# A change to a kernel

A Trainium2 kernel in raw Bass. Each change is traced through the code before it is run; then its result is given, and at the end why.

## The inputs

The reference program's inputs, by name, type and shape:

~~~text
x: float32 [128, 128, 128]
adj: float32 [128, 128, 128]
L0_gnn_W: float32 [128, 128]
L0_gnn_b: float32 [128]
L0_gnn_alpha: float32 [1]
L0_ffn_gamma: float32 [128]
L0_ffn_beta: float32 [128]
L0_ffn_Wr: float32 [128, 8]
L0_ffn_br: float32 [8]
L0_ffn_W1: float32 [8, 128, 256]
L0_ffn_b1: float32 [8, 256]
L0_ffn_W2: float32 [8, 256, 128]
L0_ffn_b2: float32 [8, 128]
~~~

## The kernel

This version passes the check below. Parts that the changes do not touch are left out, as marked.

~~~python
import math
from contextlib import ExitStack
import concourse.bass as bass
from concourse import mybir
F32 = mybir.dt.float32
F32R = mybir.dt.float32r
U32 = mybir.dt.uint32
ALU = mybir.AluOpType
ACT = mybir.ActivationFunctionType
AX = mybir.AxisListType
P = 128
T = 4
N = T * P
EPS = 1e-5
MIN_ALPHA = 1e-10
def after(group, n):
    half, parity = group
    return half + (parity + n) // 2, (parity + n) % 2
def number(group):
    return 2 * group[0] + group[1]
def build(nc, x, adj, W, b, alpha, gamma, beta, Wr, br, W1, b1, W2, b2, out):
    G = x.shape[0] // T
    E = W1.shape[0]
    C = W1.shape[2] // P
# ... lines 25 to 36 stand in the diff
    ctx = ExitStack()
    with ctx:
        def sb(name, shape, dt=F32):
            return ctx.enter_context(nc.sbuf_tensor(name, shape, dt))
        def ps(name, shape):
            return ctx.enter_context(nc.psum_tensor(name, shape, F32))
        def sem(name):
            return ctx.enter_context(nc.semaphore(name))
        gates_dram = nc.dram_tensor("gates_scratch", (2, E, T, P), F32, kind="Internal").ap()
        ident = sb("ident", [P, P])
        minus_half = sb("minus_half", [P, 2 * T])
        euler = sb("euler", [P, T])
        iota_e = sb("iota_e", [P, E])
        small_rows = sb("small_rows", [P, P])
        small_cols = sb("small_cols", [P, P])
        b1_col = small_cols[:, 0:K]
        b2_col = small_cols[:, K:K + E]
        gamma_col = small_cols[:, K + E:K + E + 1]
        beta_col = small_cols[:, K + E + 1:K + E + 2]
        W_sb = sb("W_sb", [P, P])
        WT = sb("WT", [P, P])
        bias_bc = sb("bias_bc", [P, P])
        br_bc = sb("br_bc", [P, E])
        alpha_bc = sb("alpha_bc", [P, 1])
        alpha_eff = sb("alpha_eff", [P, 1])
        Wr_sb = sb("Wr_sb", [P, E])
        w_raw = sb("w_raw", [P, K * P])
        W1_hi = sb("W1_hi", [P, K * P], F32R)
        W1_lo = sb("W1_lo", [P, K * P], F32R)
        W2_hi = sb("W2_hi", [P, K * P], F32R)
        W2_lo = sb("W2_lo", [P, K * P], F32R)
        xt = sb("xt", [P, 2, T, P])
# ... lines 69 to 78 stand in the diff
        a2T = sb("a2T", [P, N])
        hT = sb("hT", [P, N])
        xb = sb("xb", [P, T, P])
        x1 = sb("x1", [P, 2, T, P])
# ... lines 83 to 89 stand in the diff
        x_lo = sb("x_lo", [P, 2, N], F32R)
# ... lines 91 to 108 stand in the diff
        acc = sb("acc", [P, 2, N])
        out_sb = sb("out_sb", [P, 2, T, P])
        ps_h = [ps(f"ps_h{k}", [P, N]) for k in range(HB)]
        ps_y = [ps(f"ps_y{k}", [P, N]) for k in range(2)]
        ps_a = ps("ps_a", [P, N])
        ps_b = ps("ps_b", [P, N])
        small_loaded = sem("small_loaded")
        w1_loaded, w2_loaded = sem("w1_loaded"), sem("w2_loaded")
        x_loaded = [sem(f"x_loaded{k}") for k in range(2)]
        adj_loaded = [sem(f"adj_loaded{k}") for k in range(2)]
        zeroed, ident_ready, consts_ready = sem("zeroed"), sem("ident_ready"), sem("consts_ready")
        setup_ps, setup_sb = sem("setup_ps"), sem("setup_sb")
        w_hi_done, w_split = sem("w_hi_done"), sem("w_split")
# ... lines 122 to 139 stand in the diff
        hidden_ps, gelu_done = sem("hidden_ps"), sem("gelu_done")
        h_hi_ready, h_lo_ready = sem("h_hi_ready"), sem("h_lo_ready")
        y_ps, gated_ready, acc_ready = sem("y_ps"), sem("gated_ready"), sem("acc_ready")
        yT_ps, out_ready = sem("yT_ps"), sem("out_ready")
        stored = [sem(f"stored{k}") for k in range(2)]
        block = ctx.enter_context(nc.Block())
        def run(eng, start, body):
            start()
            body((0, 0))
            body((0, 1))
            with eng.Fori(1, G // 2 - 1) as half:
                body((half, 0))
                body((half, 1))
            body((G // 2 - 1, 0))
            body((G // 2 - 1, 1))
        @block.sync
        def _(sp):
            def load(g):
                p = g[1]
                if exists(after(g, -2)):
                    sp.wait_ge(xs_ready, count(1, after(g, -2), 1))
                    sp.wait_ge(a2_ready, count(1, after(g, -2), 1))
                    sp.wait_ge(xb_ready, count(1, after(g, -2), 1))
                sp.dma_start(xt[:, p], x_v[number(g)]).then_inc(x_loaded[p], 16)
                sp.dma_start(at[:, p], adj_v[number(g)]).then_inc(adj_loaded[p], 16)
            def spread_gates(g):
                p = g[1]
                sp.wait_ge(gatesT_ready, count(1, g, 1))
# ... lines 168 to 172 left out
                if exists(after(g, -2)):
                    sp.wait_ge(gated_ready, count(E, after(g, -2), E))
# ... lines 175 to 181 left out
            def start():
                load((0, 0))
                sp.dma_start(W_sb[:, :], W).then_inc(small_loaded, 16)
                sp.dma_start(bias_bc[:, :], b.partition_broadcast(P)).then_inc(small_loaded, 16)
                sp.dma_start(br_bc[:, :], br.partition_broadcast(P)).then_inc(small_loaded, 16)
                sp.dma_start(alpha_bc[:, :], alpha.partition_broadcast(P)).then_inc(small_loaded, 16)
                sp.dma_start(Wr_sb[:, :], Wr).then_inc(small_loaded, 16)
                sp.wait_ge(zeroed, 1)
                sp.dma_start(small_rows[0:K, :], b1.rearrange("e (c p) -> (e c) p", p=P)).then_inc(small_loaded, 16)
                sp.dma_start(small_rows[K:K + E, :], b2).then_inc(small_loaded, 16)
                sp.dma_start(small_rows[K + E:K + E + 1, :], gamma.partition_broadcast(1)).then_inc(small_loaded, 16)
                sp.dma_start(small_rows[K + E + 1:ROWS, :], beta.partition_broadcast(1)).then_inc(small_loaded, 16)
                sp.dma_start(w_raw[:, :].rearrange("p (e h) -> p e h", e=E),
# ... lines 195 to 197 left out
                sp.dma_start(w_raw[:, :].rearrange("p (k o) -> p k o", o=P),
# ... lines 199 to 206 left out
                    spread_gates(after(g, 1))
            run(sp, start, body)
            store((G // 2 - 1, 1))
            for p in range(2):
                sp.wait_ge(stored[p], 16 * (G // 2))
        SMALL_LOADS = 9 * 16
        @block.gpsimd
        def _(pool):
            def degree_pow(g):
                pool.wait_ge(pow_in_ready, count(1, g, 1))
                if exists(after(g, -2)):
                    pool.wait_ge(x1_ready, count(1, after(g, -2), 1))
                nc.gpsimd.tensor_tensor(pow_out[:, g[1], :], pow_in[:, :], minus_half[:, :], ALU.pow) \
                    .then_inc(pow_out_ready, 1)
                if exists(after(g, -1)):
# ... lines 222 to 229 stand in the diff
                if exists(after(g, -1)):
                    pool.wait_ge(x1_ready, count(1, after(g, -1), 1))
# ... lines 232 to 271 stand in the diff
                nc.gpsimd.memset(gates[:, :], 0.0)
                nc.gpsimd.memset(minus_half[:, :], -0.5)
                nc.gpsimd.memset(euler[:, :], math.e)
                nc.gpsimd.iota(iota_e[:, :], [[1, E]], base=0, channel_multiplier=0,
                               allow_small_or_imprecise_dtypes=True).then_inc(consts_ready, 1)
                pool.wait_ge(ident_ready, 1)
                nc.gpsimd.affine_select(out=ident[:, :], in_=ident[:, :], compare_op=ALU.not_equal, fill=1.0,
                                        base=0, pattern=[[-1, P]], channel_multiplier=1).then_inc(ident_ready, 1)
                pool.wait_ge(small_loaded, SMALL_LOADS)
                nc.gpsimd.tensor_scalar(alpha_eff[:, :], alpha_bc[:, :], MIN_ALPHA, None, ALU.max).then_inc(alpha_ready, 1)
                pool.wait_ge(alpha_ready, 1)
                pool.wait_ge(consts_ready, 1)
# ... lines 284 to 327 stand in the diff
                    act.wait_ge(conv_ps, count(1, after(g, -1), 1))
                nc.scalar.activation(hT[:, :], ps_b[:, :], ACT.Copy).then_inc(hT_ready, 1)
            def scale_xn(g):
                act.wait_ge(xcT_ps, count(1, g, 1))
                if exists(after(g, -1)):
                    act.wait_ge(logits_ps, count(1, after(g, -1), 1))
                    act.wait_ge(x_lo_ready, count(1, after(g, -1), 1))
                if exists(after(g, -2)):
                    act.wait_ge(hidden_ps, count(K, after(g, -2), K))
                nc.scalar.activation(x_hi[:, g[1], :], ps_a[:, :], ACT.Identity, bias=beta_col, scale=gamma_col) \
                    .then_inc(x_hi_ready, 1)
                nc.scalar.activation(xn[:, :], ps_a[:, :], ACT.Identity, bias=beta_col, scale=gamma_col) \
                    .then_inc(xn_ready, 1)
            def evacuate_gatesT(g):
                act.wait_ge(gatesT_ps, count(1, g, 1))
                if exists(after(g, -1)):
                    act.wait_ge(gates_stored, count(16, after(g, -1), 16))
                nc.scalar.activation(gatesT[:, :], ps_a[:, 0:P], ACT.Copy).then_inc(gatesT_ready, 1)
            def start():
                act.wait_ge(setup_ps, 1)
# ... lines 348 to 369 stand in the diff
            def split_weights(loaded, n, hi, lo):
                dve.wait_ge(loaded, 16)
                nc.vector.tensor_copy(hi[:, :], w_raw[:, :]).then_inc(w_hi_done, 1)
                dve.wait_ge(w_hi_done, n)
                nc.vector.tensor_tensor(lo[:, :], w_raw[:, :], hi[:, :].bitcast(F32), ALU.subtract).then_inc(w_split, 1)
            def front_stats(g):
                p = g[1]
                dve.wait_ge(x_loaded[p], 16 * g[0] + 16)
                for t in range(T):
                    last = nc.vector.bn_stats(x_stats[:, t, :], xt[:, p, t, :])
                last.then_inc(x_stats_ready, 1)
                dve.wait_ge(adj_loaded[p], 16 * g[0] + 16)
                dve.wait_ge(x_stats_ready, count(1, g, 1))
                nc.vector.reduce_sum(deg[:, :], at[:, p], AX.X).then_inc(deg_ready, 1)
                for t in range(T):
                    last = nc.vector.bn_aggr(x_mv[:, t, :], x_stats[:, t, :])
                last.then_inc(x_mv_ready, 1)
                dve.wait_ge(deg_ready, count(1, g, 1))
                if exists(after(g, -1)):
# ... lines 389 to 394 stand in the diff
                dve.wait_ge(scales_ready, count(1, g, 1))
                if exists(after(g, -1)):
                    dve.wait_ge(a2T_ps, count(1, after(g, -1), 1))
                for t in range(T):
# ... lines 399 to 410 stand in the diff
                if exists(after(g, -2)):
                    dve.wait_ge(out_ready, count(1, after(g, -2), 1))
                dve.wait_ge(conv_ps, count(1, g, 1))
                for t in range(T):
                    last = nc.vector.scalar_tensor_tensor(x1[:, p, t, :], ps_b[:, t * P:(t + 1) * P],
                                                          pow_out[:, p, T + t:T + t + 1], xb[:, t, :],
                                                          ALU.mult, ALU.add)
                last.then_inc(x1_ready, 1)
                dve.wait_ge(x1_ready, count(1, g, 1))
                for t in range(T):
                    last = nc.vector.bn_stats(x1_stats[:, t, :], x1[:, p, t, :])
                last.then_inc(x1_stats_ready, 1)
                dve.wait_ge(ident_ready, 2)
                dve.wait_ge(x1_stats_ready, count(1, g, 1))
                for t in range(T):
                    last = nc.vector.bn_aggr(x1_mv[:, t, :], x1_stats[:, t, :])
# ... lines 427 to 443 stand in the diff
                if exists(after(g, -2)):
                    dve.wait_ge(hidden_ps, count(K, after(g, -2), K))
                nc.vector.tensor_tensor(x_lo[:, g[1], :], xn[:, :], x_hi[:, g[1], :].bitcast(F32), ALU.subtract) \
                    .then_inc(x_lo_ready, 1)
            def top_two(g):
                dve.wait_ge(logits_ps, count(1, g, 1))
                nc.vector.tensor_tensor(logits[:, :, :], ps_b[:, 0:T * E].rearrange("p (t e) -> p t e", e=E),
                                        br_bc[:, None, :].broadcast_to([P, T, E]), ALU.add).then_inc(logits_ready, 1)
# ... lines 452 to 458 stand in the diff
                last.then_inc(top_v_ready, 1)
                dve.wait_ge(top_v_ready, count(1, g, 1))
                nc.vector.tensor_tensor(gap[:, :], top_v[:, :, 1], top_v[:, :, 0], ALU.subtract)
# ... lines 462 to 477 stand in the diff
                if e % PAIR == 0:
                    dve.wait_ge(gate_loaded[e // PAIR], count(16, g, 16))
                if e == 0:
                    to = acc[:, g[1], :]
                    if exists(after(g, -2)):
                        dve.wait_ge(yT_ps, count(1, after(g, -2), 1))
                else:
                    to = gated[:, e % 2, :]
                    if e > 2 or exists(after(g, -1)):
# ... lines 487 to 492 stand in the diff
                    dve.wait_ge(stored[g[1]], 16 * g[0])
                nc.vector.tensor_tensor(out_sb[:, g[1]], ps_a[:, :].rearrange("p (t f) -> p t f", t=T), x1[:, g[1]],
# ... lines 495 to 545 stand in the diff
                p = g[1]
                if e == 0:
                    pe.wait_ge(x_hi_ready, count(1, g, 1))
                    pe.wait_ge(x_lo_ready, count(1, g, 1))
                for c in range(C):
                    k = C * e + c
                    if k >= HB or exists(after(g, -1)):
                        pe.wait_ge(gelu_done, count(K, g, k - HB + 1))
                    w = slice(k * P, (k + 1) * P)
                    bank = ps_h[k % HB][:, :]
                    nc.tensor.matmul(bank, W1_hi[:, w], x_hi[:, p, :], start=True, stop=False)
                    nc.tensor.matmul(bank, W1_hi[:, w], x_lo[:, p, :], start=False, stop=False)
# ... lines 558 to 587 stand in the diff
                last.then_inc(hT_ps, 1)
            def project(g):
                pe.wait_ge(hT_ready, count(1, g, 1))
                for t in range(T):
                    c = slice(t * P, (t + 1) * P)
                    last = nc.tensor.matmul(ps_b[:, c], hT[:, c], WT[:, :], start=True, stop=True)
                last.then_inc(conv_ps, 1)
            def transpose_xc(g):
                pe.wait_ge(xc_ready, count(1, g, 1))
                for t in range(T):
                    last = nc.tensor.transpose(ps_a[:, t * P:(t + 1) * P], xc[:, t, :], ident[:, :])
                last.then_inc(xcT_ps, 1)
            def route(g):
                pe.wait_ge(xn_ready, count(1, g, 1))
                pe.wait_ge(x1_ready, count(1, g, 1))
                for t in range(T):
                    last = nc.tensor.matmul(ps_b[:, t * E:(t + 1) * E], xn[:, t * P:(t + 1) * P], Wr_sb[:, :],
                                            start=True, stop=True)
                last.then_inc(logits_ps, 1)
            def transpose_gates(g):
                pe.wait_ge(gates_ready, count(1, g, 1))
                pe.wait_ge(xn_ready, count(1, g, 1))
# ... lines 610 to 619 stand in the diff
                    last = nc.tensor.transpose(ps_a[:, c], acc[:, g[1], c], ident[:, :])
                last.then_inc(yT_ps, 1)
            def start():
                pe.wait_ge(ident_ready, 2)
                pe.wait_ge(small_loaded, SMALL_LOADS)
                nc.tensor.transpose(ps_a[:, 0:P], small_rows[:, :], ident[:, :])
                nc.tensor.transpose(ps_a[:, P:2 * P], W_sb[:, :], ident[:, :]).then_inc(setup_ps, 1)
                pe.wait_ge(setup_sb, 1)
                transpose_a2((0, 0))
                convolve((0, 0))
                project((0, 0))
# ... lines 631 to 663 stand in the diff
        'L0_ffn_W1', 'L0_ffn_b1', 'L0_ffn_W2', 'L0_ffn_b2']
def kernel(**inputs):
    import numpy as _np
    import concourse.bacc as _bacc
    from concourse import mybir as _mybir
    from concourse.bass_utils import run_bass_kernel_spmd as _run
    nc = _bacc.Bacc("TRN2", target_bir_lowering=False, num_devices=1)
    arrays, args = {}, []
    for name in _INS:
        a = _np.ascontiguousarray(inputs[name])
        arrays[f"in_{name}_dram"] = a
        args.append(nc.dram_tensor(f"in_{name}_dram", a.shape, _mybir.dt.from_np(a.dtype), kind="ExternalInput").ap())
    shape = inputs['x'].shape
    args.append(nc.dram_tensor("out_0_dram", shape, _mybir.dt.float32, kind="ExternalOutput").ap())
    build(nc, *args)
    r = _run(nc, [arrays], core_ids=[0])
    return r.results[0]["out_0_dram"]
~~~

## The check

Each version is built for the chip and then run in the instruction-level simulator with its race detector on. The run must end, and the outputs must be finite and agree with the reference within bounds. A version can fail by a data race, a semaphore race, a deadlock, NaN or inf, wrong values, a read of memory that it has not written, or a refusal by the build. The simulator fills memory that was never written with NaN and refuses most reads of bytes that still belong to an earlier tile.

## Change 1, to the kernel above

~~~diff
--- before.py
+++ after.py
@@ -25,12 +25,17 @@
     K = E * C
     ROWS = K + E + 2
     HB = 2 * C
+    FULL = (1, 4, 7)
+    SPLIT = [e for e in range(E) if e not in FULL]
+    S = len(SPLIT)
     PAIR = 2
     def exists(group):
         half, parity = group
         return not isinstance(half, int) or 0 <= 2 * half + parity < G
     def count(per_group, group, k):
         return per_group * number(group) + k
+    def split_count(group, e):
+        return count(S, group, SPLIT.index(e) + 1)
     x_v = x.rearrange("(g t) n f -> g n t f", t=T)
     adj_v = adj.rearrange("(g t) n m -> g n t m", t=T)
     out_v = out.rearrange("(g t) n f -> g n t f", t=T)
@@ -69,10 +74,12 @@
         at = sb("at", [P, 2, T, P])
         x_stats = sb("x_stats", [P, T, 6])
         x_mv = sb("x_mv", [P, T, 2])
+        neg_mean = sb("neg_mean", [P, T])
         deg = sb("deg", [P, T])
         pow_in = sb("pow_in", [P, 2 * T])
         pow_out = sb("pow_out", [P, 2, 2 * T])
         r_d = sb("r_d", [P, T])
+        neg_mean_r_d = sb("neg_mean_r_d", [P, T])
         alpha_deg = sb("alpha_deg", [P, T])
         xs = sb("xs", [P, T, P])
         a2 = sb("a2", [P, T, P])
@@ -83,7 +90,9 @@
         x1_stats = sb("x1_stats", [P, T, 6])
         x1_mv = sb("x1_mv", [P, T, 2])
         var2 = sb("var2", [P, T])
+        neg_mean2 = sb("neg_mean2", [P, T])
         s2 = sb("s2", [P, T])
+        neg_mean_s2 = sb("neg_mean_s2", [P, T])
         xc = sb("xc", [P, T, P])
         xn = sb("xn", [P, N])
         x_hi = sb("x_hi", [P, 2, N], F32R)
@@ -91,18 +100,16 @@
         logits = sb("logits", [P, T, E])
         top_v = sb("top_v", [P, T, 8])
         top_i = sb("top_i", [P, T, 8], U32)
-        top_f = sb("top_f", [P, T, 2])
         gap = sb("gap", [P, T])
         z = sb("z", [P, T])
         z1 = sb("z1", [P, T])
-        g1 = sb("g1", [P, T])
-        g2 = sb("g2", [P, T])
-        hot1 = sb("hot1", [P, T, E])
-        hot2 = sb("hot2", [P, T, E])
+        g12 = sb("g12", [P, T, 2])
+        hot = sb("hot", [P, T, 2, E])
+        hot_g = sb("hot_g", [P, T, 2, E])
         gates = sb("gates", [P, P])
         gatesT = sb("gatesT", [P, P])
         gate_bc = sb("gate_bc", [P, 2, E, N])
-        h32 = sb("h32", [P, 2, C, N])
+        h32 = sb("h32", [P, 4, C, N])
         h_hi = sb("h_hi", [P, 4, C, N], F32R)
         h_lo = sb("h_lo", [P, 4, C, N], F32R)
         gated = sb("gated", [P, 2, N])
@@ -122,18 +129,19 @@
         alpha_ready = sem("alpha_ready")
         x_stats_ready, x_mv_ready = sem("x_stats_ready"), sem("x_mv_ready")
         deg_ready, pow_in_ready, pow_out_ready = sem("deg_ready"), sem("pow_in_ready"), sem("pow_out_ready")
-        scales_ready = sem("scales_ready")
+        r_d_ready, scales_ready = sem("r_d_ready"), sem("scales_ready")
         xs_ready, a2_ready, xb_ready = sem("xs_ready"), sem("a2_ready"), sem("xb_ready")
         a2T_ps, a2T_ready = sem("a2T_ps"), sem("a2T_ready")
         hT_ps, hT_ready = sem("hT_ps"), sem("hT_ready")
         conv_ps, x1_ready = sem("conv_ps"), sem("x1_ready")
         x1_stats_ready, x1_mv_ready = sem("x1_stats_ready"), sem("x1_mv_ready")
+        s2_scale_ready = sem("s2_scale_ready")
         var2_ready, s2_ready, xc_ready = sem("var2_ready"), sem("s2_ready"), sem("xc_ready")
         xcT_ps, xn_ready, x_hi_ready, x_lo_ready = sem("xcT_ps"), sem("xn_ready"), sem("x_hi_ready"), sem("x_lo_ready")
         logits_ps, logits_ready = sem("logits_ps"), sem("logits_ready")
         top_v_ready, top_ready = sem("top_v_ready"), sem("top_ready")
         z_ready, z1_ready, g1_ready, g2_ready = sem("z_ready"), sem("z1_ready"), sem("g1_ready"), sem("g2_ready")
-        top_f_ready, hot_ready, gates_ready = sem("top_f_ready"), sem("hot_ready"), sem("gates_ready")
+        hot_ready, hot_g_ready, gates_ready = sem("hot_ready"), sem("hot_g_ready"), sem("gates_ready")
         gatesT_ps, gatesT_ready = sem("gatesT_ps"), sem("gatesT_ready")
         gates_stored = sem("gates_stored")
         gate_loaded = [sem(f"gate_loaded{k}") for k in range(E // PAIR)]
@@ -222,8 +230,11 @@
                     pool.wait_ge(xs_ready, count(1, after(g, -1), 1))
                     pool.wait_ge(a2_ready, count(1, after(g, -1), 1))
                 pool.wait_ge(pow_out_ready, count(1, g, 1))
-                nc.gpsimd.tensor_tensor(r_d[:, :], pow_out[:, g[1], 0:T], pow_out[:, g[1], T:2 * T], ALU.mult)
-                nc.gpsimd.tensor_scalar(alpha_deg[:, :], pow_in[:, T:2 * T], alpha_eff[:, 0:1], None, ALU.mult) \
+                nc.gpsimd.tensor_tensor(r_d[:, :], pow_out[:, g[1], 0:T], pow_out[:, g[1], T:2 * T], ALU.mult) \
+                    .then_inc(r_d_ready, 1)
+                nc.gpsimd.tensor_scalar(alpha_deg[:, :], pow_in[:, T:2 * T], alpha_eff[:, 0:1], None, ALU.mult)
+                pool.wait_ge(r_d_ready, count(1, g, 1))
+                nc.gpsimd.tensor_tensor(neg_mean_r_d[:, :], r_d[:, :], neg_mean[:, :], ALU.mult) \
                     .then_inc(scales_ready, 1)
             def add_bias(g):
                 pool.wait_ge(x_loaded[g[1]], 16 * g[0] + 16)
@@ -232,40 +243,30 @@
                 nc.gpsimd.tensor_tensor(xb[:, :, :], xt[:, g[1]], bias_bc[:, None, :].broadcast_to([P, T, P]), ALU.add) \
                     .then_inc(xb_ready, 1)
             def norm_pow(g):
+                if exists(after(g, -1)):
+                    pool.wait_ge(xc_ready, count(1, after(g, -1), 1))
                 pool.wait_ge(var2_ready, count(1, g, 1))
-                if exists(after(g, -1)):
-                    pool.wait_ge(xc_ready, count(1, after(g, -1), 1))
                 nc.gpsimd.tensor_tensor(s2[:, :], var2[:, :], minus_half[:, 0:T], ALU.pow).then_inc(s2_ready, 1)
+                pool.wait_ge(s2_ready, count(1, g, 1))
+                nc.gpsimd.tensor_tensor(neg_mean_s2[:, :], s2[:, :], neg_mean2[:, :], ALU.mult) \
+                    .then_inc(s2_scale_ready, 1)
             def gate(g):
-                pool.wait_ge(consts_ready, 1)
                 pool.wait_ge(top_ready, count(1, g, 1))
-                nc.gpsimd.tensor_copy(top_f[:, :, :], top_i[:, :, 0:2]).then_inc(top_f_ready, 1)
                 nc.gpsimd.tensor_tensor(z[:, :], euler[:, :], gap[:, :], ALU.pow).then_inc(z_ready, 1)
                 pool.wait_ge(consts_ready, 1)
                 pool.wait_ge(z_ready, count(1, g, 1))
                 nc.gpsimd.tensor_scalar(z1[:, :], z[:, :], 1.0, None, ALU.add).then_inc(z1_ready, 1)
                 pool.wait_ge(g1_ready, count(1, g, 1))
-                nc.gpsimd.tensor_tensor(g2[:, :], g1[:, :], z[:, :], ALU.mult).then_inc(g2_ready, 1)
-                pool.wait_ge(consts_ready, 1)
-                pool.wait_ge(top_f_ready, count(1, g, 1))
+                nc.gpsimd.tensor_tensor(g12[:, :, 1], g12[:, :, 0], z[:, :], ALU.mult).then_inc(g2_ready, 1)
+                pool.wait_ge(hot_ready, count(1, g, 1))
                 pool.wait_ge(g2_ready, count(1, g, 1))
-                for t in range(T):
-                    nc.gpsimd.tensor_scalar(hot1[:, t, :], iota_e[:, :], top_f[:, t, 0:1], g1[:, t:t + 1],
-                                            ALU.is_equal, ALU.mult)
-                    last = nc.gpsimd.tensor_scalar(hot2[:, t, :], iota_e[:, :], top_f[:, t, 1:2], g2[:, t:t + 1],
-                                                   ALU.is_equal, ALU.mult)
-                last.then_inc(hot_ready, 1)
-                pool.wait_ge(hot_ready, count(1, g, 1))
+                nc.gpsimd.tensor_tensor(hot_g[:, :, :, :], hot[:, :, :, :],
+                                        g12[:, :, :, None].broadcast_to([P, T, 2, E]), ALU.mult).then_inc(hot_g_ready, 1)
                 if exists(after(g, -1)):
                     pool.wait_ge(gatesT_ps, count(1, after(g, -1), 1))
-                nc.gpsimd.tensor_tensor(gates[:, 0:T * E].rearrange("p (t e) -> p t e", e=E), hot1[:, :, :],
-                                        hot2[:, :, :], ALU.add).then_inc(gates_ready, 1)
-            def accumulate(g, e):
-                pool.wait_ge(gated_ready, count(E, g, e + 1))
-                if e > 1:
-                    pool.wait_ge(acc_ready, count(E - 1, g, e - 1))
-                nc.gpsimd.tensor_tensor(acc[:, g[1], :], acc[:, g[1], :], gated[:, e % 2, :], ALU.add) \
-                    .then_inc(acc_ready, 1)
+                pool.wait_ge(hot_g_ready, count(1, g, 1))
+                nc.gpsimd.tensor_tensor(gates[:, 0:T * E].rearrange("p (t e) -> p t e", e=E), hot_g[:, :, 0, :],
+                                        hot_g[:, :, 1, :], ALU.add).then_inc(gates_ready, 1)
             def start():
                 nc.gpsimd.memset(ident[:, :], 0.0).then_inc(ident_ready, 1)
                 nc.gpsimd.memset(small_rows[:, :], 0.0).then_inc(zeroed, 1)
@@ -284,44 +285,53 @@
                 degree_pow((0, 0))
                 add_bias((0, 0))
                 norm_pow((0, 0))
+                degree_pow((0, 1))
                 gate((0, 0))
-                degree_pow((0, 1))
                 add_bias((0, 1))
             def body(g):
-                for s in range(E):
-                    if s == 0:
-                        if exists(after(g, -1)):
-                            accumulate(after(g, -1), E - 1)
-                    elif s >= 2:
-                        accumulate(g, s - 1)
-                    if s == 2 and exists(after(g, 1)):
-                        norm_pow(after(g, 1))
-                    if s == 5 and exists(after(g, 1)):
-                        gate(after(g, 1))
-                    if s == 6 and exists(after(g, 2)):
-                        degree_pow(after(g, 2))
-                        add_bias(after(g, 2))
+                if exists(after(g, 1)):
+                    norm_pow(after(g, 1))
+                if exists(after(g, 2)):
+                    degree_pow(after(g, 2))
+                if exists(after(g, 1)):
+                    gate(after(g, 1))
+                if exists(after(g, 2)):
+                    add_bias(after(g, 2))
             run(pool, start, body)
-            accumulate((G // 2 - 1, 1), E - 1)
         @block.scalar
         def _(act):
             def hidden(g, e):
+                if e >= 4 or exists(after(g, -1)):
+                    act.wait_ge(y_ps, count(E, g, e - 3))
                 for c in range(C):
                     k = C * e + c
                     act.wait_ge(hidden_ps, count(K, g, k + 1))
-                    if c == 0 and (e >= 2 or exists(after(g, -1))):
-                        act.wait_ge(h_lo_ready, count(E, g, e - 1))
-                    nc.scalar.activation(h32[:, e % 2, c, :], ps_h[k % HB][:, :], ACT.Gelu, bias=b1_col[:, k:k + 1]) \
+                    nc.scalar.activation(h32[:, e % 4, c, :], ps_h[k % HB][:, :], ACT.Gelu, bias=b1_col[:, k:k + 1]) \
                         .then_inc(gelu_done, 1)
-                act.wait_ge(gelu_done, count(K, g, C * (e + 1)))
-                if e >= 4 or exists(after(g, -1)):
-                    act.wait_ge(y_ps, count(E, g, e - 3))
-                nc.scalar.activation(h_hi[:, e % 4], h32[:, e % 2], ACT.Copy).then_inc(h_hi_ready, 1)
+                if e in SPLIT:
+                    act.wait_ge(gelu_done, count(K, g, C * (e + 1)))
+                    nc.scalar.activation(h_hi[:, e % 4], h32[:, e % 4], ACT.Copy).then_inc(h_hi_ready, 1)
+            def scale_x(g):
+                act.wait_ge(scales_ready, count(1, g, 1))
+                if exists(after(g, -1)):
+                    act.wait_ge(hT_ps, count(1, after(g, -1), 1))
+                for t in range(T):
+                    last = nc.scalar.activation(xs[:, t, :], xt[:, g[1], t, :], ACT.Identity,
+                                                bias=neg_mean_r_d[:, t:t + 1], scale=r_d[:, t:t + 1])
+                last.then_inc(xs_ready, 1)
+            def scale_x1(g):
+                act.wait_ge(s2_scale_ready, count(1, g, 1))
+                if exists(after(g, -1)):
+                    act.wait_ge(xcT_ps, count(1, after(g, -1), 1))
+                for t in range(T):
+                    last = nc.scalar.activation(xc[:, t, :], x1[:, g[1], t, :], ACT.Identity,
+                                                bias=neg_mean_s2[:, t:t + 1], scale=s2[:, t:t + 1])
+                last.then_inc(xc_ready, 1)
             def evacuate_a2T(g):
                 act.wait_ge(a2T_ps, count(1, g, 1))
                 if exists(after(g, -1)):
                     act.wait_ge(hT_ps, count(1, after(g, -1), 1))
-                nc.scalar.activation(a2T[:, :], ps_a[:, :], ACT.Copy).then_inc(a2T_ready, 1)
+                nc.scalar.activation(a2T[:, :], ps_b[:, :], ACT.Copy).then_inc(a2T_ready, 1)
             def evacuate_hT(g):
                 act.wait_ge(hT_ps, count(1, g, 1))
                 if exists(after(g, -1)):
@@ -348,22 +358,29 @@
                 nc.scalar.activation(small_cols[:, :], ps_a[:, 0:P], ACT.Copy)
                 nc.scalar.activation(WT[:, :], ps_a[:, P:2 * P], ACT.Copy).then_inc(setup_sb, 1)
                 act.wait_ge(setup_sb, 1)
+                scale_x((0, 0))
                 evacuate_a2T((0, 0))
                 evacuate_hT((0, 0))
+                scale_x1((0, 0))
                 scale_xn((0, 0))
                 evacuate_gatesT((0, 0))
+                scale_x((0, 1))
+                evacuate_a2T((0, 1))
                 hidden((0, 0), 0)
                 hidden((0, 0), 1)
             def body(g):
+                steps = {1: evacuate_hT, 3: scale_x1, 4: scale_xn, 7: evacuate_gatesT}
                 for s in range(E):
                     if s + 2 < E:
                         hidden(g, s + 2)
                     elif exists(after(g, 1)):
                         hidden(after(g, 1), s + 2 - E)
-                    if exists(after(g, 1)):
-                        step = {0: evacuate_a2T, 1: evacuate_hT, 4: scale_xn, 7: evacuate_gatesT}.get(s)
-                        if step:
-                            step(after(g, 1))
+                    if s in steps and exists(after(g, 1)):
+                        steps[s](after(g, 1))
+                    if s == 5 and exists(after(g, 2)):
+                        scale_x(after(g, 2))
+                    if s == 7 and exists(after(g, 2)):
+                        evacuate_a2T(after(g, 2))
             run(act, start, body)
         @block.vector
         def _(dve):
@@ -389,6 +406,7 @@
                     dve.wait_ge(scales_ready, count(1, after(g, -1), 1))
                 nc.vector.scalar_tensor_tensor(pow_in[:, T:2 * T], deg[:, :], 0.0, deg[:, :], ALU.is_equal, ALU.add)
                 dve.wait_ge(x_mv_ready, count(1, g, 1))
+                nc.vector.tensor_scalar(neg_mean[:, :], x_mv[:, :, 0], -1.0, None, ALU.mult)
                 nc.vector.tensor_scalar(pow_in[:, 0:T], x_mv[:, :, 1], EPS, None, ALU.add).then_inc(pow_in_ready, 1)
             def front_scale(g):
                 p = g[1]
@@ -399,12 +417,6 @@
                     last = nc.vector.scalar_tensor_tensor(a2[:, t, :], ident[:, :], alpha_deg[:, t:t + 1],
                                                           at[:, p, t, :], ALU.mult, ALU.add)
                 last.then_inc(a2_ready, 1)
-                if exists(after(g, -1)):
-                    dve.wait_ge(hT_ps, count(1, after(g, -1), 1))
-                for t in range(T):
-                    last = nc.vector.tensor_scalar(xs[:, t, :], xt[:, p, t, :], x_mv[:, t, 0:1], r_d[:, t:t + 1],
-                                                   ALU.subtract, ALU.mult)
-                last.then_inc(xs_ready, 1)
             def residual(g):
                 p = g[1]
                 dve.wait_ge(xb_ready, count(1, g, 1))
@@ -427,17 +439,10 @@
                 last.then_inc(x1_mv_ready, 1)
                 dve.wait_ge(x1_mv_ready, count(1, g, 1))
                 if exists(after(g, -1)):
-                    dve.wait_ge(s2_ready, count(1, after(g, -1), 1))
+                    dve.wait_ge(s2_scale_ready, count(1, after(g, -1), 1))
+                nc.vector.tensor_scalar(neg_mean2[:, :], x1_mv[:, :, 0], -1.0, None, ALU.mult)
                 nc.vector.tensor_scalar(var2[:, :], x1_mv[:, :, 1], 1.0 + EPS, EPS * EPS, ALU.mult, ALU.add) \
                     .then_inc(var2_ready, 1)
-            def center(g):
-                dve.wait_ge(s2_ready, count(1, g, 1))
-                if exists(after(g, -1)):
-                    dve.wait_ge(xcT_ps, count(1, after(g, -1), 1))
-                for t in range(T):
-                    last = nc.vector.tensor_scalar(xc[:, t, :], x1[:, g[1], t, :], x1_mv[:, t, 0:1], s2[:, t:t + 1],
-                                                   ALU.subtract, ALU.mult)
-                last.then_inc(xc_ready, 1)
             def split_x(g):
                 dve.wait_ge(x_hi_ready, count(1, g, 1))
                 dve.wait_ge(xn_ready, count(1, g, 1))
@@ -452,7 +457,6 @@
                 dve.wait_ge(ident_ready, 2)
                 dve.wait_ge(logits_ready, count(1, g, 1))
                 if exists(after(g, -1)):
-                    dve.wait_ge(top_f_ready, count(1, after(g, -1), 1))
                     dve.wait_ge(z_ready, count(1, after(g, -1), 1))
                 for t in range(T):
                     last = nc.vector.max(top_v[:, t, :], logits[:, t, :])
@@ -462,16 +466,22 @@
                 for t in range(T):
                     last = nc.vector.max_index(top_i[:, t, :], top_v[:, t, :], logits[:, t, :])
                 last.then_inc(top_ready, 1)
+                dve.wait_ge(top_ready, count(1, g, 1))
+                if exists(after(g, -1)):
+                    dve.wait_ge(hot_g_ready, count(1, after(g, -1), 1))
+                nc.vector.tensor_tensor(hot[:, :, :, :], iota_e[:, None, None, :].broadcast_to([P, T, 2, E]),
+                                        top_i[:, :, 0:2, None].broadcast_to([P, T, 2, E]), ALU.is_equal) \
+                    .then_inc(hot_ready, 1)
             def gate_reciprocal(g):
                 dve.wait_ge(z1_ready, count(1, g, 1))
                 if exists(after(g, -1)):
-                    dve.wait_ge(hot_ready, count(1, after(g, -1), 1))
-                nc.vector.reciprocal(g1[:, :], z1[:, :]).then_inc(g1_ready, 1)
+                    dve.wait_ge(hot_g_ready, count(1, after(g, -1), 1))
+                nc.vector.reciprocal(g12[:, :, 0], z1[:, :]).then_inc(g1_ready, 1)
             def split_h(g, e):
-                dve.wait_ge(h_hi_ready, count(E, g, e + 1))
+                dve.wait_ge(h_hi_ready, split_count(g, e))
                 if e >= 4 or exists(after(g, -1)):
                     dve.wait_ge(y_ps, count(E, g, e - 3))
-                nc.vector.tensor_tensor(h_lo[:, e % 4], h32[:, e % 2], h_hi[:, e % 4].bitcast(F32), ALU.subtract) \
+                nc.vector.tensor_tensor(h_lo[:, e % 4], h32[:, e % 4], h_hi[:, e % 4].bitcast(F32), ALU.subtract) \
                     .then_inc(h_lo_ready, 1)
             def gate_y(g, e):
                 dve.wait_ge(y_ps, count(E, g, e + 1))
@@ -487,6 +497,12 @@
                         dve.wait_ge(acc_ready, count(E - 1, g, max(e - 2, 0)))
                 nc.vector.scalar_tensor_tensor(to, ps_y[e % 2][:, :], b2_col[:, e:e + 1], gate_bc[:, g[1], e, :],
                                                ALU.add, ALU.mult).then_inc(gated_ready, 1)
+            def accumulate(g, e):
+                dve.wait_ge(gated_ready, count(E, g, e + 1))
+                if e > 1:
+                    dve.wait_ge(acc_ready, count(E - 1, g, e - 1))
+                nc.vector.tensor_tensor(acc[:, g[1], :], acc[:, g[1], :], gated[:, e % 2, :], ALU.add) \
+                    .then_inc(acc_ready, 1)
             def finish(g):
                 dve.wait_ge(yT_ps, count(1, g, 1))
                 if exists(after(g, -2)):
@@ -495,51 +511,52 @@
                                         ALU.add).then_inc(out_ready, 1)
             def start():
                 dve.wait_ge(ident_ready, 2)
+                dve.wait_ge(consts_ready, 1)
                 front_stats((0, 0))
                 front_scale((0, 0))
                 split_weights(w1_loaded, 1, W1_hi, W1_lo)
                 residual((0, 0))
-                center((0, 0))
+                front_stats((0, 1))
+                dve.wait_ge(small_loaded, SMALL_LOADS)
                 split_x((0, 0))
-                dve.wait_ge(small_loaded, SMALL_LOADS)
+                front_scale((0, 1))
                 top_two((0, 0))
                 gate_reciprocal((0, 0))
                 split_weights(w2_loaded, 2, W2_hi, W2_lo)
                 dve.wait_ge(setup_sb, 1)
-                split_h((0, 0), 0)
-                front_stats((0, 1))
-                front_scale((0, 1))
+                if 0 in SPLIT:
+                    split_h((0, 0), 0)
             def body(g):
-                nxt = after(g, 1)
+                before, nxt = after(g, -1), after(g, 1)
                 for s in range(E):
-                    if s + 1 < E:
-                        split_h(g, s + 1)
-                    elif exists(nxt):
-                        split_h(nxt, 0)
-                    if s > 0:
-                        gate_y(g, s - 1)
-                    elif exists(after(g, -1)):
-                        gate_y(after(g, -1), E - 1)
-                    if s == 1 and exists(after(g, -1)):
-                        finish(after(g, -1))
+                    last_g, last_e = (g, s - 1) if s else (before, E - 1)
+                    next_g, next_e = (g, s + 1) if s + 1 < E else (nxt, 0)
+                    if exists(last_g):
+                        gate_y(last_g, last_e)
+                    if exists(next_g) and next_e in SPLIT:
+                        split_h(next_g, next_e)
+                    if exists(last_g) and last_e > 0:
+                        accumulate(last_g, last_e)
+                    if s == 2 and exists(before):
+                        finish(before)
                     if exists(nxt):
                         if s == 2:
                             residual(nxt)
-                        if s == 3:
-                            center(nxt)
                         if s == 5:
                             split_x(nxt)
                             top_two(nxt)
                         if s == 6:
                             gate_reciprocal(nxt)
                     if exists(after(g, 2)):
-                        if s == 6:
+                        if s == 3:
                             front_stats(after(g, 2))
-                        if s == 7:
+                        if s == 5:
                             front_scale(after(g, 2))
             run(dve, start, body)
-            gate_y((G // 2 - 1, 1), E - 1)
-            finish((G // 2 - 1, 1))
+            last = (G // 2 - 1, 1)
+            gate_y(last, E - 1)
+            accumulate(last, E - 1)
+            finish(last)
         @block.tensor
         def _(pe):
             def layer1(g, e):
@@ -558,30 +575,34 @@
                     nc.tensor.matmul(bank, W1_lo[:, w], x_hi[:, p, :], start=False, stop=True).then_inc(hidden_ps, 1)
             def layer2(g, e):
                 bank = ps_y[e % 2][:, :]
-                pe.wait_ge(h_hi_ready, count(E, g, e + 1))
+                w = [slice(k * P, (k + 1) * P) for k in range(C * e, C * (e + 1))]
                 if e >= 2 or exists(after(g, -1)):
                     pe.wait_ge(gated_ready, count(E, g, e - 1))
-                for c in range(C):
-                    w = slice((C * e + c) * P, (C * e + c + 1) * P)
-                    nc.tensor.matmul(bank, W2_hi[:, w], h_hi[:, e % 4, c, :], start=(c == 0), stop=False)
-                    nc.tensor.matmul(bank, W2_lo[:, w], h_hi[:, e % 4, c, :], start=False, stop=False)
-                pe.wait_ge(h_lo_ready, count(E, g, e + 1))
-                for c in range(C):
-                    w = slice((C * e + c) * P, (C * e + c + 1) * P)
-                    last = nc.tensor.matmul(bank, W2_hi[:, w], h_lo[:, e % 4, c, :], start=False, stop=(c == C - 1))
+                if e in FULL:
+                    pe.wait_ge(gelu_done, count(K, g, C * (e + 1)))
+                    for c in range(C):
+                        last = nc.tensor.matmul(bank, w_raw[:, w[c]], h32[:, e % 4, c, :], start=(c == 0),
+                                                stop=(c == C - 1))
+                else:
+                    pe.wait_ge(h_hi_ready, split_count(g, e))
+                    for c in range(C):
+                        nc.tensor.matmul(bank, W2_hi[:, w[c]], h_hi[:, e % 4, c, :], start=(c == 0), stop=False)
+                        nc.tensor.matmul(bank, W2_lo[:, w[c]], h_hi[:, e % 4, c, :], start=False, stop=False)
+                    pe.wait_ge(h_lo_ready, split_count(g, e))
+                    for c in range(C):
+                        last = nc.tensor.matmul(bank, W2_hi[:, w[c]], h_lo[:, e % 4, c, :], start=False,
+                                                stop=(c == C - 1))
                 last.then_inc(y_ps, 1)
             def transpose_a2(g):
                 pe.wait_ge(a2_ready, count(1, g, 1))
                 if exists(after(g, -1)):
-                    pe.wait_ge(gatesT_ready, count(1, after(g, -1), 1))
-                for t in range(T):
-                    last = nc.tensor.transpose(ps_a[:, t * P:(t + 1) * P], a2[:, t, :], ident[:, :])
+                    pe.wait_ge(logits_ready, count(1, after(g, -1), 1))
+                for t in range(T):
+                    last = nc.tensor.transpose(ps_b[:, t * P:(t + 1) * P], a2[:, t, :], ident[:, :])
                 last.then_inc(a2T_ps, 1)
             def convolve(g):
                 pe.wait_ge(xs_ready, count(1, g, 1))
                 pe.wait_ge(a2T_ready, count(1, g, 1))
-                if exists(after(g, -1)):
-                    pe.wait_ge(logits_ready, count(1, after(g, -1), 1))
                 for t in range(T):
                     c = slice(t * P, (t + 1) * P)
                     last = nc.tensor.matmul(ps_b[:, c], xs[:, t, :], a2T[:, c], start=True, stop=True)
@@ -610,10 +631,9 @@
                 nc.tensor.transpose(ps_a[:, 0:P], gates[:, :], ident[:, :]).then_inc(gatesT_ps, 1)
             def transpose_y(g):
                 pe.wait_ge(acc_ready, count(E - 1, g, E - 1))
-                if exists(after(g, 2)):
-                    pe.wait_ge(a2T_ready, count(1, after(g, 2), 1))
+                if exists(after(g, 1)):
+                    pe.wait_ge(gatesT_ready, count(1, after(g, 1), 1))
                 else:
-                    pe.wait_ge(gatesT_ready, G)
                     pe.wait_ge(out_ready, count(1, after(g, -1), 1))
                 for t in range(T):
                     c = slice(t * P, (t + 1) * P)
@@ -631,33 +651,28 @@
                 transpose_xc((0, 0))
                 route((0, 0))
                 transpose_gates((0, 0))
+                transpose_a2((0, 1))
                 pe.wait_ge(w_split, 1)
                 layer1((0, 0), 0)
                 layer1((0, 0), 1)
                 pe.wait_ge(w_split, 2)
             def body(g):
-                nxt = after(g, 1)
+                before, nxt = after(g, -1), after(g, 1)
                 for s in range(E):
                     if s + 2 < E:
                         layer1(g, s + 2)
                     elif exists(nxt):
                         layer1(nxt, s + 2 - E)
-                    if exists(nxt):
-                        if s == 0:
-                            transpose_a2(nxt)
-                        if s == 1:
-                            convolve(nxt)
-                        if s == 2:
-                            project(nxt)
-                        if s == 4:
-                            transpose_xc(nxt)
-                        if s == 5:
-                            route(nxt)
-                        if s == 7:
-                            transpose_gates(nxt)
-                    if s == 1 and exists(after(g, -1)):
-                        transpose_y(after(g, -1))
+                    if s == 1 and exists(before):
+                        transpose_y(before)
+                    if s == 7 and exists(nxt):
+                        transpose_gates(nxt)
                     layer2(g, s)
+                    steps = {0: convolve, 1: project, 3: transpose_xc, 4: route}
+                    if s in steps and exists(nxt):
+                        steps[s](nxt)
+                    if s == 7 and exists(after(g, 2)):
+                        transpose_a2(after(g, 2))
             run(pe, start, body)
             transpose_y((G // 2 - 1, 1))
 _INS = ['x', 'adj', 'L0_gnn_W', 'L0_gnn_b', 'L0_gnn_alpha', 'L0_ffn_gamma', 'L0_ffn_beta', 'L0_ffn_Wr', 'L0_ffn_br',
~~~

### Trace

1. Hunks in order.
 - `FULL`, `SPLIT`, `split_count`: indices.
 - New SBUF: `neg_mean`, `neg_mean_r_d`, `neg_mean2`, `neg_mean_s2`, `g12`, `hot`, `hot_g`; `h32` goes from 2 to 4 slots; `top_f`, `g1`, `g2`, `hot1`, `hot2` go.
 - Semaphores `r_d_ready`, `s2_scale_ready`, `hot_g_ready` come; `top_f_ready` goes.
 - Pool: negated-mean products, `gate` on `hot`/`g12`, `accumulate` removed, new order.
 - Scalar: `scale_x`, `scale_x1`; a2T evacuated from `ps_b`; `hidden` splits only SPLIT experts.
 - Vector: xs and `center` removed, `hot` and `accumulate` added, new order.
 - PE: `layer2` FULL path on `w_raw`/`h32`, `transpose_a2` into `ps_b`, `transpose_y` wait, new order.

2. Sizes. Steps up to s=7 suggest E=8. PSUM is 2C+4 banks, so C=2 fills 8. Then K=16, SPLIT=[0,2,3,5,6], S=5. `h32` grows by 8 KiB to 16 KiB. The large tensors (weights 40 KiB, `gate_bc` 32, h tensors 48, the rest about 50) come to about 172 KiB. The Trainium skill's SBUF page gives about 208 KiB usable, so there is room.

3. Does `w_raw` hold W2 when a FULL expert reads it? DVE waits `w2_loaded` and incs `w_split` to 2. PE does `pe.wait_ge(w_split, 2)` before the body. Nothing printed rewrites it later. The W2 layout `(k o)` is the one `W2_hi` copies, so slice k fits. Both operands are fp32, 512 columns, one bank.

4. `h32` slots. `hidden(g,e)` first waits y_ps >= 8g+e-3, meaning layer2 of e-4 finished. For g=1, e=1 that is 6: layer2(0,5). Slot 1 belonged to e=5. Could DVE still read the slot? If e-4 is split, PE waited for `h_lo_ready` before its last matmuls, so `y_ps` implies the subtraction is complete. If it is full, only PE reads it. `h_hi` and `h_lo` follow the same count.

5. Split counts. ACT incs `h_hi_ready` for 0,2,3,5,6: values 5g+1..5g+5. DVE splits at s=1 (e=2), s=2 (3), s=4 (5), s=5 (6), s=7 (next 0), and `start` does e=0. Both PE waits use `split_count`. For g=1, e=3 the value is 8, third of the second group. Order agrees. FULL waits gelu_done 16g+2(e+1), both chunks.

6. `ps_b` now takes a2T. Sequence for group g: transpose_a2, ACT read, convolve (waits `a2T_ready`), ACT read, project (waits `hT_ready`), DVE x1, route (waits `x1_ready`), DVE logits. The next `transpose_a2` waits `logits_ready` of g-1. So the wait dropped from `convolve` is subsumed. No two engines meet in the bank.

7. `ps_a`. Body(g) has transpose_y(g-1) at s=1, transpose_xc(g+1) at s=3, transpose_gates(g+1) at s=7. transpose_y waits gatesT_ready(g). Does transpose_xc(g+1) overwrite what `finish(g-1)` reads? It waits `xc_ready`, from ACT after `s2_scale_ready`, from Pool after `var2_ready`, from `residual(g+1)`, which waits out_ready of g-1. Closed. In body((0,0)) no transpose_y runs; xc_ready for (0,1) comes from ACT behind evacuate_gatesT((0,0)), and the ScalarE queue is strict FIFO. The last transpose_y waits out_ready of the group before.

8. Negated means. `neg_mean` is written before `pow_in`, whose inc Pool awaits; its overwrite sits behind the printed tail wait `scales_ready` of g-1, incremented by the product that reads it. Pool waits `r_d_ready` before reading r_d. r_d and its product are overwritten only after `xs_ready` of g-1, now ACT's inc. `neg_mean2` waits `s2_scale_ready` of g-1; `s2` and `neg_mean_s2` wait `xc_ready` of g-1. Values: x·r − mean·r equals (x−mean)·r. The per-partition scale and bias are legal for ACTIVATE.

9. xt lifetime. `scale_x` reads xt on ACT after `scales_ready`, which derives from DVE's x_loaded wait. SP's reload waits xs_ready of g-2. xs overwrite waits hT_ps of g-1, xc overwrite waits xcT_ps of g-1.

10. Gating. Who writes `iota_e` before DVE reads it? Pool's iota incs `consts_ready`, and DVE `start` now waits for 1. `top_i` uint32 against fp32 iota: VectorE computes in fp32 and converts integers, exact for 0..7. Shapes are [P,T,2,E], three free dimensions. `hot` and `g12[:, :, 0]` overwrite only after hot_g_ready of g-1. `g12[:, :, 1]` is written after `g1_ready` and read after `g2_ready`. Is `hot_g` rewritten while the add reads it? gates_ready(g) releases transpose_gates(g), ahead of route(g+1) on PE, ahead of hot_ready(g+1), which Pool awaits. `top_i` is covered by the same chain.

11. Accumulation. gate_y(g,e) waits acc_ready 7g+max(e-2,0). At e=3 that is 7g+1, and accumulate(1) was issued at s=2, before gate_y(3) at s=4. At e=1 it is 7g, issued at s=0 as accumulate(g-1,7), before gate_y(1) at s=2. accumulate(e) waits 7g+e-1. Single incrementing engine. transpose_y waits 7g+7.

12. Deadlock, start. DVE: stats00, scale00, W1 split, residual00, stats01, split_x, scale01, top_two00. Pool: degree00, bias00, norm00, degree01, gate00. scale01 needs degree01, which needs stats01 and `xs_ready` 1 from ACT's first scale_x: no cycle. PE's transpose_a2((0,1)) needs a2 of scale01 and logits00. ACT's scale_x01 follows evacuate_gatesT00, which needs gate00, which needs only DVE's top_two and reciprocal. stats01 now precedes top_two00, so load((0,1)) must not sit behind spread_gates((0,0)) on SP. Those SP lines are left out; this stays open and is not guessed.

13. Deadlock, middle trip.
 - convolve at s=0 needs xs and a2T, given by the previous body.
 - transpose_y at s=1 needs DVE s=0.
 - DVE s=2 needs project, PE s=1.
 - xc at PE s=3 needs ACT s=3, where hidden(5) needs layer1(5), first in PE s=3, and layer2(1).
 - DVE s=5 top_two needs route, PE s=4; layer2(5) needs split_h(5), DVE s=4.
 - layer1(next,0) at PE s=6 needs split_x, DVE s=5.
 - transpose_gates at PE s=7 before layer2(7) needs reciprocal, DVE s=6, whose gate_y(5) needs layer2(5) only.
 - Pool's degree(g+2) needs DVE s=3 stats and precedes gate, so front_scale at DVE s=5 is fed.
 No cycle appears.

14. Last trips. In body(last), missing neighbours are guarded by `exists`. After it gate_y(7), accumulate(7), finish run, and PE's final transpose_y needs acc_ready 7G and the previous out_ready, given at DVE s=2.

15. Weighing. Nothing printed breaks. The riskiest new access is the FULL path reading `h32` and `w_raw` on PE; it is closed by `act.wait_ge(y_ps, count(E, g, e - 3))` ahead of the gelus and `pe.wait_ge(w_split, 2)`. Residual doubt is the unseen SP order and the mixed-dtype compare. The forecast is a pass.

Verdict before the run: it passes the check (chance of passing: 84 in 100).

### Result

The version passed the check.

## Why change 1 passed

A near version deadlocked:

~~~text
DeadlockException: Deadlock detected!
simulate(): machine quiescent with 7 timeline(s) still parked — deadlock:
  Core 0: PL waits for DVE, DVE waits for PL.
  The program has branches, so an instruction said to be still to come may never run.
  Core 0: PL is stuck at I-262 (TensorTensor, kernel.py:255): top_ready (Sem144) is 0 and must be >= 1. DVE I-1133 (MaxIndex, kernel.py:467) would add 1, but comes 15 instructions after I-1115, where DVE is stuck; 5 more instructions would add to it.
[cut]
~~~

From that version to this one:

~~~diff
--- before.py
+++ after.py
@@ -286,6 +286,6 @@
                 add_bias((0, 0))
                 norm_pow((0, 0))
+                degree_pow((0, 1))
                 gate((0, 0))
-                degree_pow((0, 1))
                 add_bias((0, 1))
             def body(g):
~~~

The easiest place to break is the start-up order between Pool and DVE. DVE's `start` issues `front_scale((0, 1))` before `top_two((0, 0))`. `front_scale` waits `scales_ready` for its group, count 2 for (0, 1), and only `degree_pow((0, 1))` on Pool supplies the second increment. Pool's `gate((0, 0))` begins with `pool.wait_ge(top_ready, count(1, g, 1))`, which `top_two((0, 0))` must meet. The line `degree_pow((0, 1))`, placed before `gate((0, 0))`, keeps this acyclic: it needs DVE's `front_stats((0, 1))` and `front_scale((0, 0))`, both earlier on DVE, and `scale_x((0, 0))` on ACT.

The near version had these two calls the other way round. Its message has PL stuck at I-262 with `top_ready` 0, needing 1, while the MaxIndex I-1133 that would add it comes 15 instructions after I-1115, where DVE is stuck. I-1115 is likely the `scales_ready` wait in `front_scale((0, 1))`; the printed part does not name that wait, but says "DVE waits for PL". The deciding rule, that an instruction behind a blocked wait on its own queue cannot satisfy another engine's wait, is shown by the message; the cyclic order comes from the code.

The trace in hindsight. The forecast was right. Step 12 decided it, listing both queues with degree01 ahead of gate00 and tracing scale01 to degree01. Two statements are too narrow. Step 12, "gate00, which needs only DVE's top_two and reciprocal": `gate` also waits `consts_ready` 1, and it sits behind `degree_pow((0, 1))` on Pool. Step 13, "whose gate_y(5) needs layer2(5) only": it also waits `acc_ready` 7g+3, supplied by `accumulate(g, 3)` at DVE s=4. Neither opens a cycle. Step 12 left the omitted SP lines open; the run shows that they do not block. Step 15's doubt about the mixed-dtype compare is settled for the build and the simulator; on the chip, not run. The trace named no second fault.

To carry over. When in-order engine queues are reordered to prefetch the next group, check the start-up code separately: for each wait that one engine now meets earlier, confirm that the engine supplying it does so before its own wait on something still behind that point.
